# A change to a kernel

A Trainium2 kernel in raw Bass. Each change is traced through the code before it is run; then its result is given, and at the end why.

## The inputs

From the reference program:

~~~python
kernel_name = 'mk_perceiver_d1_seqx_r8_dd0bd0'
~~~

The reference program's inputs, by name, type and shape:

~~~text
x: float32 [32, 64, 128]
ctx_512: float32 [32, 1601, 64]
L0_xattn_ln1_g: float32 [128]
L0_xattn_ln1_b: float32 [128]
L0_xattn_ln2_g: float32 [128]
L0_xattn_ln2_b: float32 [128]
L0_xattn_a1_wq: float32 [16, 128, 32]
L0_xattn_a1_wk: float32 [16, 128, 32]
L0_xattn_a1_wv: float32 [16, 128, 32]
L0_xattn_a1_li1_w: float32 [512, 128]
L0_xattn_a1_li1_b: float32 [128]
L0_xattn_a1_lnx_g: float32 [128]
L0_xattn_a1_lnx_b: float32 [128]
L0_xattn_a1_lny_g: float32 [128]
L0_xattn_a1_lny_b: float32 [128]
L0_xattn_a1_ln3_g: float32 [128]
L0_xattn_a1_ln3_b: float32 [128]
L0_xattn_a1_li2_w: float32 [128, 512]
L0_xattn_a1_li2_b: float32 [512]
L0_xattn_a1_li3_w: float32 [512, 128]
L0_xattn_a1_li3_b: float32 [128]
L0_xattn_a2_wq: float32 [16, 128, 32]
L0_xattn_a2_wk: float32 [16, 64, 32]
L0_xattn_a2_wv: float32 [16, 64, 32]
L0_xattn_a2_li1_w: float32 [512, 128]
L0_xattn_a2_li1_b: float32 [128]
L0_xattn_a2_lnx_g: float32 [128]
L0_xattn_a2_lnx_b: float32 [128]
L0_xattn_a2_lny_g: float32 [64]
L0_xattn_a2_lny_b: float32 [64]
L0_xattn_a2_ln3_g: float32 [128]
L0_xattn_a2_ln3_b: float32 [128]
L0_xattn_a2_li2_w: float32 [128, 512]
L0_xattn_a2_li2_b: float32 [512]
L0_xattn_a2_li3_w: float32 [512, 128]
L0_xattn_a2_li3_b: float32 [128]
L0_attn_Wq: float32 [128, 128]
L0_attn_bq: float32 [128]
L0_attn_Wk1: float32 [128, 128]
L0_attn_bk1: float32 [128]
L0_attn_Wv: float32 [128, 128]
L0_attn_bv: float32 [128]
L0_attn_Wk2: float32 [128, 128]
L0_attn_bk2: float32 [128]
L0_attn_Wp: float32 [128, 128]
L0_attn_bp: float32 [128]
L0_ffn_shared_w1: float32 [256, 128]
L0_ffn_shared_w2: float32 [128, 256]
L0_ffn_expert_w1: float32 [8, 256, 128]
L0_ffn_expert_w2: float32 [8, 128, 256]
L0_ffn_router_w: float32 [8, 128]
L0_ffn_ln_gamma: float32 [128]
L0_ffn_ln_beta: float32 [128]
~~~

## The kernel

This version passes the check below. Parts that the changes do not touch are left out, as marked.

~~~python
from contextlib import ExitStack
import concourse.bass as bass
from concourse import mybir
F32 = mybir.dt.float32
F16 = mybir.dt.float16
ALU = mybir.AluOpType
ACT = mybir.ActivationFunctionType
AX = mybir.AxisListType
P = 128
B, S, C = 32, 64, 128
T, CY = 1601, 64
H, D = 16, 32
TOK = B * S
GROUPS = 4
GB = B // GROUPS
GT = GB * S // P
GN = GB * S
FF = 4 * C
FT = FF // P
# ... lines 20 to 28 left out
HB = 4
HS = H * S
class Chain:
    def __init__(self, eng, sem, base):
        self.eng, self.sem, self.base, self.n = eng, sem, base, 0
    def __call__(self, ins):
        self.n += 1
        ins.then_inc(self.sem, 1)
        self.eng.wait_ge(self.sem, self.base + self.n)
def spread(ap, shape):
    return ap.unsqueeze(len(ap.shape)).broadcast_to(shape)
def perceiver_kernel(nc, a, out):
    with ExitStack() as whole:
        def sb(name, shape, dt=F32, scope=whole):
            return scope.enter_context(nc.sbuf_tensor(name, shape, dt))
        ps = whole.enter_context(nc.psum_tensor("banks", [P, 8, 512], F32))
# ... lines 45 to 55 left out
        rows = ["xattn_ln1_g", "xattn_ln1_b", "xattn_ln2_g", "xattn_ln2_b", "xattn_a1_li1_b", "xattn_a1_li3_b",
# ... lines 57 to 62 left out
        w["query_fold"] = sb("query_fold", [P, H, 2, CY])
        w["value_fold"] = sb("value_fold", [P, H // 2, C])
# ... lines 65 to 67 left out
        w["before"] = sb("before", [P, P])
# ... lines 69 to 71 left out
        w["later"] = sb("later", [P, S])
# ... lines 73 to 75 left out
        w["s2"] = sb("s2", [P, NX])
        w["router"] = sb("router", [P, NE])
        w["iota_down"] = sb("iota_down", [P, NE])
# ... lines 79 to 86 stand in the diff
                latent_self_attention(nc, a, w, ps, lambda n, s, d=F32: sb("self_" + n, s, d, inner))
        w["attended"] = sb("attended", [P, B, 512])
        with ExitStack() as inner:
            cross_attention(nc, a, w, ps, lambda n, s, d=F32: sb("cross_" + n, s, d, inner))
        with ExitStack() as inner:
            finish_tokens(nc, a, out, w, ps, lambda n, s, d=F32: sb("fin_" + n, s, d, inner))
# ... lines 93 to 106 stand in the diff
        low2 = sb("low2", [P, NX, FE])
        half1 = sb("half1", [P, 2 * NX])
        half2 = sb("half2", [P, NX])
# ... lines 110 to 118 left out
        attn_in, ffn_in, vec_in, rest_in = sem("attn_in"), sem("ffn_in"), sem("vec_in"), sem("rest_in")
# ... lines 120 to 122 left out
        filled, by_act, by_dve = sem("filled"), sem("by_act"), sem("by_dve")
        attn_n = [0]
        ffn_n = [0]
        vec_n = [0]
# ... lines 127 to 141 stand in the diff
                sp.dma_start(x[:, :, :], a["x"].rearrange("(i b) s c -> (b s) i c", b=2)).then_inc(x_in, 16)
                for n in ("L0_xattn_ln1_g", "L0_xattn_ln1_b"):
                    sp.dma_start(w["row"][:, w["row_of"][n], :], a[n].partition_broadcast(P)).then_inc(ln1_in, 16)
# ... lines 145 to 153 stand in the diff
                sp.dma_start(w2[:, 1:, :], a["L0_ffn_expert_w2"].rearrange("e d f -> d e f")).then_inc(ffn_in, 16)
                sp.dma_start(router_rows[:, :], a["L0_ffn_router_w"]).then_inc(ffn_in, 16)
                ffn_n[0] = 80
                for n in ("a1", "a2"):
                    sp.dma_start(w["li2"][n][:, :], a[f"L0_xattn_{n}_li2_w"]).then_inc(rest_in, 16)
                    sp.dma_start(w["li3"][n][:, :, :], a[f"L0_xattn_{n}_li3_w"].rearrange("(k p) c -> p k c", p=P)).then_inc(rest_in, 16)
                    rest_n[0] += 32
                for k, n in enumerate(("Wq", "Wk1", "Wv", "Wk2")):
                    sp.dma_start(w["qkvz"][:, k, :], a["L0_attn_" + n]).then_inc(rest_in, 16)
                    rest_n[0] += 16
                sp.dma_start(w["wp"][:, :], a["L0_attn_Wp"]).then_inc(rest_in, 16)
                rest_n[0] += 16
                for n in ("a1", "a2"):
                    for f in range(FT):
                        src = a[f"L0_xattn_{n}_li2_b"][P * f:P * f + P]
                        sp.dma_start(w["li2_b"][n][:, f:f + 1], src.unsqueeze(1)).then_inc(rest_in, 16)
                        rest_n[0] += 16
                for n, i in w["row_of"].items():
                    if n in ("L0_xattn_ln1_g", "L0_xattn_ln1_b"):
                        continue
                    sp.dma_start(w["row"][:, i, :], a[n].partition_broadcast(P)).then_inc(rest_in, 16)
                    rest_n[0] += 16
                for k, n in enumerate(("bq", "bk1", "bv", "bk2")):
                    sp.dma_start(w["qkvz_b"][:, k, :], a["L0_attn_" + n].partition_broadcast(P)).then_inc(rest_in, 16)
                    rest_n[0] += 16
                sp.wait_ge(rest_in, rest_n[0])
            @block.scalar
            def _(act):
                for n, i in w["vec_of"].items():
                    src = a[n]
# ... lines 184 to 200 stand in the diff
                    elif kind == "value_fold":
                        dst = w["value_fold"][:, :, :].rearrange("p (q r) c -> p q r c", r=4)[:, :, k, :]
                        last = act.copy(dst, bank[:, 0:2 * C].rearrange("p (k c) -> p k c", k=2))
                    elif kind == "turn_x":
                        last = act.copy(w["xqT"][:, 4 * P * k:4 * P * k + 4 * P], bank)
                    elif kind == "router":
                        last = act.copy(w["router"][:, :], bank[:, 0:NE])
# ... lines 208 to 210 left out
                    last.then_inc(by_act, 1)
            @block.gpsimd
            def _(pool):
# ... lines 214 to 239 left out
                step(pool.memset(w["later"][:, :], 1.0))
                for p0 in (0, S):
# ... lines 242 to 247 stand in the diff
            def _(dve):
                step = Chain(dve, dve_steps, 0)
                dve.wait_ge(x_in, 16)
                step(norms.on_vector(dve, step, 0, 0, n0, x))
                dve.wait_ge(attn_in, attn_n[0])
# ... lines 253 to 257 left out
                def ternary(wide_w, low, scale, half, neg, n, width, done, scaled_too=False):
                    step(nc.vector.tensor_reduce(half[:, :], wide_w[:, :, :], AX.X, ALU.add, apply_absolute_value=True))
                    step(nc.vector.tensor_scalar(scale[:, :], half[:, :], 1.0 / width, MAGIC_MIN_SCALE, ALU.mult, ALU.max))
                    step(nc.vector.tensor_scalar(half[:, :], scale[:, :], 0.5, None, ALU.mult))
                    step(nc.vector.tensor_scalar(neg[:, :], scale[:, :], -0.5, None, ALU.mult))
                    step(nc.vector.tensor_tensor(low[:, :, :], wide_w[:, :, :], spread(neg[:, :], [P, n, width]), ALU.is_lt))
                    step(nc.vector.tensor_tensor(wide_w[:, :, :], wide_w[:, :, :], spread(half[:, :], [P, n, width]), ALU.is_gt))
                    last = nc.vector.tensor_tensor(wide_w[:, :, :], wide_w[:, :, :], low[:, :, :], ALU.subtract)
                    if scaled_too:
                        step(last)
# ... lines 268 to 274 stand in the diff
                    if kind == "turn_narrow":
                        raw = turned_raw[k]
                        step(nc.vector.tensor_copy(raw[:, :, :], bank[:, 0:4 * CY].rearrange("p (k c) -> p k c", k=4)))
                        for q in range(4):
                            for u in range(2 if k == "a2_wk" else 1):
                                dst = key_turned[:, q, u, :] if k == "a2_wk" else value_turned[:, q, :]
# ... lines 281 to 287 stand in the diff
                dve.wait_ge(ln1_in, 32)
                step(nc.vector.tensor_tensor(n0[:, :, :], n0[:, :, :], wide_row(w, "L0_xattn_ln1_g", NT), ALU.mult))
# ... lines 290 to 295 left out
            @block.tensor
            def _(pe):
                pe.wait_ge(attn_in, attn_n[0])
                pe.wait_ge(pool_steps, 2)
                ident = w["ident"]
                for n, (kind, k) in enumerate(items):
                    if n >= 4:
                        wait_taken(pe, n - 4)
                    bank = ps[:, n % 4, :]
                    four = bank.rearrange("p (k c) -> p k c", k=4)
# ... lines 306 to 321 left out
                    elif kind == "router":
                        pe.wait_ge(ffn_in, ffn_n[0])
                        last = nc.tensor.transpose(bank[:, 0:NE], router_rows[:, :], ident[0:NE, 0:NE])
                    elif kind == "turn_x":
                        pe.wait_ge(x_normed, 1)
                        for q in range(4):
                            last = nc.tensor.transpose(four[:, q, :], n0[:, 4 * k + q, :], ident[:, :])
                    elif kind in ("t1", "t2"):
                        pe.wait_ge(tern1 if kind == "t1" else tern2, 1)
                        src = w1[:, :, :] if kind == "t1" else w2[:, :, :].rearrange("p e (k f) -> p (e k) f", k=2)
# ... lines 332 to 350 stand in the diff
    def __init__(self, nc, sb, var_ready, rstd_ready, per, tag, tiles=GT):
        self.nc, self.per, self.var_ready, self.rstd_ready, self.tiles = nc, per, var_ready, rstd_ready, tiles
# ... lines 353 to 356 left out
    def moments(self, dve, step, src):
# ... lines 358 to 380 left out
def latent_self_attention(nc, a, w, ps, sb):
    with ExitStack() as ctx:
        sem = lambda n: ctx.enter_context(nc.semaphore("s_" + n))
        n0 = sb("n0", [P, GT, C])
        xo = sb("xo", [P, GT, C])
        x3 = sb("x3_group", [P, GT, C])
# ... lines 387 to 394 stand in the diff
        prob = sb("prob", [P, 2, H, S])
        probT = sb("probT", [P, 2, H // 2, P])
        hid = sb("hid", [P, FT, GN])
        dve_steps = sem("dve_steps")
        var_ready, rstd_ready = sem("var_ready"), sem("rstd_ready")
        xy_ready = sem("xy_ready")
# ... lines 401 to 406 stand in the diff
        NORMS = 3
# ... lines 408 to 442 stand in the diff
                with pool.Fori(0, GROUPS) as g:
                    for p in range(pairs):
                        pool.wait_ge(normed, g * pairs + (p + 1))
                        pool.tensor_tensor(prob[:, p % 2, :, :], prob[:, p % 2, :, :],
                                           w["later"][:, :].unsqueeze(1).broadcast_to([P, H, S]), ALU.mult).then_inc(masked, 1)
                    for k in range(NORMS):
                        norms.on_pool(pool, g, k, w["minus_half"])
            @block.vector
            def _(dve):
                tt = nc.vector.tensor_tensor
                four = lambda b: ps[:, b, :].rearrange("p (i c) -> p i c", i=GT)
                def attention(g, step):
                    step(tt(xo[:, :, :], w["x3"][:, bass.ds(g * GT, GT), :], wide_row(w, "L0_xattn_a1_li1_b"), ALU.add))
                    def shift(p):
                        dve.wait_ge(scored, g * pairs + (p + 1))
                        sc = ps[:, 2 * (p % 2):2 * (p % 2) + 2, :].rearrange("p k (h t) -> p (k h) t", t=S)
                        step(nc.vector.tensor_reduce(mx[:, p % 2, :], sc, AX.X, ALU.max))
                        if p >= 2:
                            dve.wait_ge(probs_turned, g * pairs + (p - 1))
                        tt(prob[:, p % 2, :, :], sc, spread(mx[:, p % 2, :], [P, H, S]), ALU.subtract).then_inc(shifted, 1)
                    def normalise(p):
                        dve.wait_ge(exped, g * pairs + (p + 1))
                        step(nc.vector.tensor_reduce(den[:, p % 2, :], prob[:, p % 2, :, :], AX.X, ALU.add))
                        step(nc.vector.reciprocal(rden[:, p % 2, :], den[:, p % 2, :]))
                        tt(prob[:, p % 2, :, :], prob[:, p % 2, :, :], spread(rden[:, p % 2, :], [P, H, S]), ALU.mult).then_inc(normed, 1)
# ... lines 468 to 477 stand in the diff
                            take(arg[0], x)
                        elif kind == "moments3":
                            dve.wait_ge(attended_pair, g * pairs + pairs)
                            step(tt(xo[:, :, :], xo[:, :, :], four(SUMS), ALU.add))
                            norms.moments(dve, step, xo)
                        elif kind == "apply3":
# ... lines 484 to 506 left out
                walk(FIRST, 0)
                with dve.Fori(0, GROUPS - 1) as g:
                    one_pass(g, SCHEDULE)
                one_pass(GROUPS - 1, LAST)
            @block.scalar
            def _(act):
                act.sem_inc(q_taken, 1)
                def features(x):
                    src = w["xqT"][:, bass.ds(x * GN, GN)]
# ... lines 516 to 525 stand in the diff
                            take(arg[0], x)
                        elif kind == "turn3":
                            act.wait_ge(n3_turned, g + 1)
                            act.activation(h3T[:, :], ps[:, TURN, :], ACT.Identity, scale=vec("a1_ln3_g"), bias=vec("a1_ln3_b")).then_inc(h3_ready, 1)
                        elif kind == "hid":
                            f = arg[0]
                            act.wait_ge(hid_filled, g * FT + (f + 1))
                            act.activation(hid[:, f, :], ps[:, HID + f % 2, :], ACT.Gelu, bias=w["li2_b"]["a1"][:, f:f + 1]).then_inc(hid_ready, 1)
                        elif kind == "turnq":
                            act.wait_ge(q_turned, g + 1)
                            act.activation(w["xqT"][:, bass.ds(g * GN, GN)], ps[:, TURN, :], ACT.Identity, scale=vec("a2_lnx_g"),
                                           bias=vec("a2_lnx_b")).then_inc(q_taken, 1)
# ... lines 538 to 554 stand in the diff
                features(0)
                walk(FIRST, 0)
                with act.Fori(0, GROUPS - 1) as g:
                    attention(g, False)
                    walk(SCHEDULE, g + 1, g)
                attention(GROUPS - 1, True)
                walk(LAST, GROUPS, GROUPS - 1)
                act.wait_ge(q_taken, GROUPS + 1)
            @block.tensor
            def _(pe):
                ident = w["ident"]
                def turn(src, done):
                    for i in range(GT):
                        last = nc.tensor.transpose(ps[:, TURN, P * i:P * i + P], src[:, i, :], ident[:, :])
                    last.then_inc(done, 1)
                def make(n, x, g=None):
                    if n == 0:
# ... lines 572 to 594 stand in the diff
                        if kind == "item":
                            make(arg[0], x, g)
                        elif kind == "turn3":
                            pe.wait_ge(n3_ready, g + 1)
                            pe.wait_ge(q_taken, g + 1)
                            turn(n0, n3_turned)
                        elif kind == "hid":
# ... lines 602 to 604 left out
                            if f >= 2:
                                pe.wait_ge(hid_ready, g * FT + (f - 1))
                            nc.tensor.matmul(ps[:, HID + f % 2, :], w["li2"]["a1"][:, P * f:P * f + P], h3T[:, :], start=True, stop=True).then_inc(hid_filled, 1)
                        elif kind == "mlp":
                            pe.wait_ge(hid_ready, g * FT + FT)
                            for i in range(GT):
                                for f in range(FT):
                                    last = nc.tensor.matmul(ps[:, SUMS, C * i:C * i + C], hid[:, f, P * i:P * i + P], w["li3"]["a1"][:, f, :],
                                                            start=(f == 0), stop=(f == FT - 1))
                            last.then_inc(mlp_done, 1)
                        elif kind == "turnq":
# ... lines 616 to 631 stand in the diff
                        pe.wait_ge(masked, g * pairs + (p + 1))
                        if p >= 1:
                            pe.wait_ge(probT_ready, g * pairs + p)
                        flat = prob[:, p % 2, :, :].rearrange("p (k j) t -> p k (j t)", j=2)
                        for k in range(H // 2):
# ... lines 637 to 655 stand in the diff
                    walk(SCHEDULE, g + 1, g)
                attention(GROUPS - 1)
                walk(LAST, GROUPS, GROUPS - 1)
def cross_attention(nc, a, w, ps, sb):
    RING, SCORE, SUM = 4, 0, 7
    with ExitStack() as ctx:
        sem = lambda n: ctx.enter_context(nc.semaphore("c_" + n))
# ... lines 663 to 686 left out
        scored, exp_done, summed, sum_out = sem("scored"), sem("exp_done"), sem("summed"), sem("sum_out")
# ... lines 688 to 694 left out
        rows = [("rows",)]
# ... lines 696 to 715 left out
        ITEMS = sum(len(s) for i in range(HB) for s in schedule(i, False))
        QUERIES, FIRST = 4 * (HB // 2), len(first)
        PASSES = B // HB
        class Ring:
            def __init__(self, base):
                self.base, self.n = base, 0
            def take(self):
                n = self.n
                self.n += 1
                return n
        def slot_of(x):
            return x % HB
        with nc.Block() as block:
            @block.sync
            def _(sp):
                def load(x, slot):
                    sp.wait_ge(raw_free, x + 1)
                    src = a["ctx_512"][bass.ds(x, 1), :, :].rearrange("o t c -> (o t) c")
                    sp.dma_start(raw[:, slot % 2, 0:TJ - 1, :], src[0:P * (TJ - 1), :].rearrange("(p j) c -> p j c", j=TJ - 1)).then_inc(raw_in[slot % 2], 16)
                    sp.dma_start(raw[0:TLAST, slot % 2, TJ - 1, :], src[P * (TJ - 1):T, :]).then_inc(raw_in[slot % 2], 16)
                def place_max(x, slot):
                    sp.wait_ge(rows_ready, x + 1)
                    sp.dma_start(q_hi[0:1, slot, :], max_rows[:, :]).then_inc(rows_in, 16)
# ... lines 739 to 751 left out
            def _(pool):
# ... lines 753 to 758 left out
                def normalise(x, slot):
# ... lines 760 to 779 left out
                def one_pass(g, last):
                    for i in range(HB if not last else HB - 2):
                        pool.wait_ge(summed, (g * HB + i) * TJ + 2)
# ... lines 783 to 788 left out
            def _(dve):
                copy = nc.vector.tensor_copy
# ... lines 791 to 800 left out
                def take(ring, item, x, slot):
                    n = ring.take()
                    bank = ps[:, RING + n % 3, :]
                    kind = item[0]
                    dve.wait_ge(ring_filled, ring.base + (n + 1))
                    if kind == "turn":
                        m = (P * 8, P * (TJ - 8))[item[1]]
                        last = copy(ctx_T[:, slot, P * 8 * item[1]:P * 8 * item[1] + m], bank.bitcast(F16)[:, 0:m])
                    elif kind == "query":
                        dve.wait_ge(hi_done, ring.queries + 1)
                        ring.queries += 1
                        k = item[1]
                        v = lambda t: t[:, slot:slot + 2, :].rearrange("p b (h s) -> p h b s", h=H)[:, 4 * k:4 * k + 4, :, :]
                        last = nc.vector.tensor_tensor(v(q_lo), bank.rearrange("p (h b s) -> p h b s", h=4, b=2), v(q_hi), ALU.subtract)
                    elif kind == "score":
                        last = nc.vector.tensor_reduce(part_max[:, item[1], item[2]:item[2] + 1], bank, AX.X, ALU.max)
                    elif kind == "rest":
                        q = item[1]
                        last = nc.vector.tensor_reduce(part_max[:, 4 * q:4 * q + 4, FULL], bank[:, 0:4 * REST].rearrange("p (k t) -> p k t", k=4),
                                                       AX.X, ALU.max)
                    else:
                        last = copy(max_rows[:, :], ps[0:H // 2, RING + n % 3, 0:P])
                    last.then_inc(ring_done, 1)
                    if kind == "rows":
                        dve.wait_ge(ring_done, ring.base + (n + 1))
                        dve.sem_inc(rows_ready, 1)
# ... lines 827 to 866 left out
            def _(act):
                act.sem_inc(exp_done, 2)
                act.sem_inc(sum_out, 1)
                def high(n, base, k, slot):
                    act.wait_ge(ring_filled, base + (n + 1))
                    v = q_hi[:, slot:slot + 2, :].rearrange("p b (h s) -> p h b s", h=H)[:, 4 * k:4 * k + 4, :, :]
                    act.copy(v, ps[:, RING + n % 3, :].rearrange("p (h b s) -> p h b s", h=4, b=2)).then_inc(hi_done, 1)
                def sums_out(x):
                    act.wait_ge(summed, x * TJ + (TJ + 2))
                    act.copy(w["attended"][:, bass.ds(x, 1), :].rearrange("p o n -> p (o n)"), ps[:, SUM, :]).then_inc(sum_out, 1)
# ... lines 877 to 879 left out
                def one_pass(g, last):
                    ring = Ring(g * ITEMS + FIRST)
                    for i in range(HB):
                        x = g * HB + i
                        for j, items in enumerate(schedule(i, last)):
                            t = x * TJ + j
                            act.wait_ge(scored, t + 1)
                            act.wait_ge(summed, t + 1)
# ... lines 888 to 901 left out
            def _(pe):
                pe.sem_inc(summed, 2)
                pe.sem_inc(parts_turned, 1)
                def put(ring, item, x, slot):
                    n = ring.take()
                    bank = ps[:, RING + n % 3, :]
# ... lines 908 to 919 left out
                            last = nc.tensor.matmul(bank[:, P * h:P * h + P], w["query_fold"][:, 4 * k + h, :, :].rearrange("p u c -> p (u c)"),
                                                    w["xqT"][:, bass.ds(x * S, 2 * S)], start=True, stop=True)
# ... lines 922 to 953 left out
                def tile_sum(x, i, j):
# ... lines 955 to 964 left out
                    last.then_inc(summed, 1)
# ... lines 966 to 983 left out
def finish_tokens(nc, a, out, w, ps, sb):
    with ExitStack() as ctx:
        sem = lambda n: ctx.enter_context(nc.semaphore("f_" + n))
        den = sb("den", [P, 2, B * 512 // P])
        both = sb("both", [P, P])
        out_bias = sb("out_bias", [P, 1, C])
        att = sb("att", [P, GB, H // 2, S])
# ... lines 991 to 996 left out
        hid = sb("hid", [P, FT, GN])
# ... lines 998 to 1004 left out
        pairs = spare[:, 0:4, :].rearrange("p (u k) (d c) -> p u (k d) c", u=2, c=C)
# ... lines 1006 to 1021 left out
        norm_ready, turned, nT_ready = sem("norm_ready"), sem("turned"), sem("nT_ready")
# ... lines 1023 to 1034 left out
        RING, SUMS, TURN = 4, 6, 7
# ... lines 1036 to 1050 left out
        before = [s for s in BODY if s[0] not in ("up", "down")]
        experts = [s for s in BODY if s[0] in ("up", "down")]
        with nc.Block() as block:
            @block.sync
            def _(sp):
                rows = [w["attended"][CY * half:CY * half + 1, :, :].rearrange("p b n -> p (b n)") for half in range(2)]
                for half in range(2):
                    sp.dma_start(den[:, half, :], rows[half]).then_inc(den_in, 16)
                sp.dma_start(x0[:, :, :], xv[:, 0:GT, :]).then_inc(x0_in, 16)
                sp.wait_ge(den_inv, 1)
                for half in range(2):
                    sp.dma_start(rows[half], den[:, half, :]).then_inc(inv_in, 16)
                def store(y):
                    sp.wait_ge(acc_done, y * NX + (NX + 2))
                    sp.dma_start(ov[:, bass.ds(y * GT, GT), :], acc[:, :, :]).then_inc(out_stored, 16)
                with sp.Fori(0, GROUPS - 1) as y:
                    sp.wait_ge(added_ready, y + 1)
# ... lines 1068 to 1106 left out
            def _(dve):
# ... lines 1108 to 1117 left out
                def walk(schedule, x, y=None):
                    step = Chain(dve, dve_steps, x * STEPS)
                    for kind, *arg in schedule:
# ... lines 1121 to 1162 left out
                        elif kind == "sum":
                            half = arg[1]
# ... lines 1165 to 1170 left out
                            if half == 1:
                                dve.wait_ge(sums_read, x * 4 * GT + (2 * n + 2))
                                dst = o1[:, n, :] if n < GT else o2[:, n - GT, :]
# ... lines 1174 to 1244 left out
            def _(pe):
# ... lines 1246 to 1248 left out
                    last = nc.tensor.matmul(ps[:, SUMS, 0:C], both[:, :], w["value_fold"][:, k, :], start=(k == 0), stop=(k == H // 2 - 1))
# ... lines 1250 to 1252 left out
                def walk(schedule, x, y=None):
                    for kind, *arg in schedule:
# ... lines 1255 to 1264 left out
                                    last = nc.tensor.matmul(ps[S * u:S * u + S, SUMS, C * n:C * n + C], att[:, 2 * n + u, k, :], w["value_fold"][:, k, :],
                                                            start=(k == 0), stop=(k == H // 2 - 1))
# ... lines 1267 to 1297 left out
                        elif kind == "sum":
                            half = arg[1]
# ... lines 1300 to 1347 left out
~~~

## The check

Each version is built for the chip and then run in the instruction-level simulator with its race detector on. The run must end, and the outputs must be finite and agree with the reference within bounds. A version can fail by a data race, a semaphore race, a deadlock, NaN or inf, wrong values, a read of memory that it has not written, or a refusal by the build. The simulator fills memory that was never written with NaN and refuses most reads of bytes that still belong to an earlier tile.

## Change 1, to the kernel above

~~~diff
--- before.py
+++ after.py
@@ -79,8 +79,10 @@
         w["x3"] = sb("x3", [P, TOK // P, C])
         w["xqT"] = sb("xqT", [P, TOK])
         with ExitStack() as scope:
-            w["key_fold"] = sb("key_fold", [P, H, C], F32, scope)
-            w["value_fold1"] = sb("value_fold1", [P, 2, H // 2, C], F32, scope)
+            w["a1"] = {n: sb(f"a1_{n}", [P, H, D], F32, scope) for n in ("wq", "wk", "wv")}
+            w["a1"]["li1"] = sb("a1_li1", [P, 4, C], F32, scope)
+            w["keys"] = sb("keys", [P, H // 4, GB, 4, S], F32, scope)
+            w["values"] = sb("values", [P, GB, H // 2, 2, D], F32, scope)
             with ExitStack() as inner:
                 prepare_weights(nc, a, w, ps, lambda n, s, d=F32: sb("prep_" + n, s, d, inner))
             with ExitStack() as inner:
@@ -93,14 +95,14 @@
 def prepare_weights(nc, a, w, ps, sb):
     with ExitStack() as ctx:
         sem = lambda n: ctx.enter_context(nc.semaphore("p_" + n))
-        wide = {n: sb(f"w_{n}", [P, H, D]) for n in ("a1_wq", "a1_wk", "a1_wv", "a2_wq")}
+        wide = {"a2_wq": sb("w_a2_wq", [P, H, D])}
         narrow = {n: sb(f"w_{n}", [CY, H, D]) for n in ("a2_wk", "a2_wv")}
         narrow_g = {n: sb(f"wg_{n}", [CY, H, D]) for n in ("a2_wk", "a2_wv")}
         turned = {n: sb(f"t_{n}", [P, 4, P]) for n in wide}
         turned_raw = {n: sb(f"tr_{n}", [P, 4, CY]) for n in narrow}
         key_turned = sb("key_turned", [P, 4, 2, CY])
         value_turned = sb("value_turned", [P, 4, CY])
-        li1 = {n: sb(f"li1_{n}", [P, 4, C]) for n in ("a1", "a2")}
+        li1 = sb("li1", [P, 4, C])
         w1 = sb("w1", [P, 2 * NX, C])
         w2 = sb("w2", [P, NX, FE])
         low1 = sb("low1", [P, 2 * NX, C])
@@ -127,15 +129,15 @@
         rest_n = [0]
         items = [("turn_wide", n) for n in wide] + [("turn_narrow", n) for n in narrow]
         items += [("value_bias", None)]
-        items += [(k, r) for r in range(4) for k in ("key_fold", "value_fold1", "query_fold", "value_fold")]
+        items += [(k, r) for r in range(4) for k in ("query_fold", "value_fold")]
         items += [("turn_x", q) for q in range(NT // 4)] + [("router", None)]
         items += [("t1", q) for q in range(5)] + [("t2", q) for q in range(5)]
-        NARROW = 3
-        assert [n for n, (kind, k) in enumerate(items) if kind in ("turn_narrow", "value_bias")] == [4, 5, 6]
+        by_vector = [kind in ("turn_narrow", "value_bias") for kind, k in items]
         def wait_taken(eng, n):
-            if n >= 4:
-                eng.wait_ge(by_dve, min(n - 3, NARROW))
-            eng.wait_ge(by_act, n + 1 if n < 4 else max(4, n + 1 - NARROW))
+            of_dve = sum(by_vector[:n + 1])
+            if of_dve:
+                eng.wait_ge(by_dve, of_dve)
+            eng.wait_ge(by_act, n + 1 - of_dve)
         with nc.Block() as block:
             @block.sync
             def _(sp):
@@ -145,9 +147,12 @@
                 for n, t in list(wide.items()) + list(narrow.items()):
                     sp.dma_start(t[:, :, :], a["L0_xattn_" + n].rearrange("h c d -> c h d")).then_inc(attn_in, 16)
                     attn_n[0] += 16
-                for n, t in li1.items():
-                    sp.dma_start(t[:, :, :], a[f"L0_xattn_{n}_li1_w"].rearrange("(k p) c -> p k c", p=P)).then_inc(attn_in, 16)
-                    attn_n[0] += 16
+                sp.dma_start(li1[:, :, :], a["L0_xattn_a2_li1_w"].rearrange("(k p) c -> p k c", p=P)).then_inc(attn_in, 16)
+                attn_n[0] += 16
+                for n in ("wq", "wk", "wv"):
+                    sp.dma_start(w["a1"][n][:, :, :], a["L0_xattn_a1_" + n].rearrange("h c d -> c h d")).then_inc(rest_in, 16)
+                sp.dma_start(w["a1"]["li1"][:, :, :], a["L0_xattn_a1_li1_w"].rearrange("(k p) c -> p k c", p=P)).then_inc(rest_in, 16)
+                rest_n[0] += 64
                 sp.dma_start(w1[:, 0:2, :], a["L0_ffn_shared_w1"].rearrange("(k p) d -> p k d", p=P)).then_inc(ffn_in, 16)
                 sp.dma_start(w1[:, 2:, :], a["L0_ffn_expert_w1"].rearrange("e (k p) d -> p (e k) d", p=P)).then_inc(ffn_in, 16)
                 sp.dma_start(w2[:, 0, :], a["L0_ffn_shared_w2"]).then_inc(ffn_in, 16)
@@ -184,17 +189,13 @@
                     act.dma_start(w["vec"][0:src.shape[0], i:i + 1], src.unsqueeze(1)).then_inc(vec_in, 16)
                     vec_n[0] += 16
                 for n, (kind, k) in enumerate(items):
-                    if n in (4, 5, 6):
+                    if by_vector[n]:
                         continue
                     act.wait_ge(filled, n + 1)
                     bank = ps[:, n % 4, :]
                     four = bank.rearrange("p (k c) -> p k c", k=4)
                     if kind == "turn_wide":
                         last = act.copy(turned[k][:, :, :], four)
-                    elif kind == "key_fold":
-                        last = act.copy(w["key_fold"][:, :, :].rearrange("p (q r) c -> p q r c", r=4)[:, :, k, :], four)
-                    elif kind == "value_fold1":
-                        last = act.copy(w["value_fold1"][:, k % 2, k // 2::2, :], four)
                     elif kind == "query_fold":
                         dst = w["query_fold"][:, :, :, :].rearrange("p (q r) u c -> p q r (u c)", r=4)[:, :, k, :]
                         last = act.copy(dst, four)
@@ -242,6 +243,8 @@
                     v = w["later"][p0:p0 + S, :]
                     step(pool.affine_select(out=v, in_=v, compare_op=ALU.is_ge, fill=0.0, base=-1,
                                             pattern=[[1, S]], channel_multiplier=-1))
+                step(pool.memset(w["keys"][:, :, :, :, :], 0.0))
+                step(pool.memset(w["values"][:, :, :, :, :], 0.0))
                 for e in range(NE):
                     step(pool.memset(w["iota_down"][:, e:e + 1], float(NE - e)))
             @block.vector
@@ -268,7 +271,7 @@
                         last = nc.vector.tensor_tensor(wide_w[:, :, :], wide_w[:, :, :], spread(scale[:, :], [P, n, width]), ALU.mult)
                     last.then_inc(done, 1)
                 for n, (kind, k) in enumerate(items):
-                    if n not in (4, 5, 6):
+                    if not by_vector[n]:
                         continue
                     dve.wait_ge(filled, n + 1)
                     bank = ps[:, n % 4, :]
@@ -281,7 +284,7 @@
                                 last = nc.vector.tensor_scalar(dst, raw[:, q, :], raw[:, q, 0:1],
                                                                QUERY_SCALE if k == "a2_wk" else 1.0, ALU.subtract, ALU.mult)
                     else:
-                        dve.wait_ge(by_dve, n - 4)
+                        dve.wait_ge(by_dve, 2)
                         last = nc.vector.tensor_copy(value_turned[:, :, 0], bank[:, 0:4])
                     last.then_inc(by_dve, 1)
                 step(norms.on_vector(dve, step, 0, 1, n0, n0))
@@ -332,19 +335,15 @@
                         for q in range(min(4, 2 * NX - 4 * k)):
                             last = nc.tensor.transpose(four[:, q, :], src[:, 4 * k + q, :], ident[:, :])
                     else:
-                        wait_taken(pe, 6)
+                        wait_taken(pe, 3)
                         for q in range(4):
                             rows = slice(r0, r0 + D)
-                            if kind == "key_fold":
-                                o, l, r = four[:, q, :], turned["a1_wk"][rows, q, :], turned["a1_wq"][rows, q, :]
-                            elif kind == "value_fold1":
-                                o, l, r = four[:, q, :], turned["a1_wv"][rows, q, :], li1["a1"][rows, q, :]
-                            elif kind == "query_fold":
+                            if kind == "query_fold":
                                 o, l = four[:, q, :], turned["a2_wq"][rows, q, :]
                                 r = key_turned[rows, q, :, :].rearrange("p u c -> p (u c)")
                             else:
                                 o = ps[CY * (q // 2):CY * (q // 2) + CY, n % 4, C * (q % 2):C * (q % 2) + C]
-                                l, r = value_turned[rows, q, :], li1["a2"][rows, q, :]
+                                l, r = value_turned[rows, q, :], li1[rows, q, :]
                             last = nc.tensor.matmul(o, l, r, start=True, stop=True)
                     last.then_inc(filled, 1)
 class Norms:
@@ -387,8 +386,9 @@
         xnT = sb("xnT", [P, GN])
         ynT = sb("ynT", [P, GN])
         h3T = sb("h3T", [P, GN])
-        keys = sb("keys", [P, GB, H, S])
-        values = sb("values", [P, GB, H // 2, C])
+        keys, values = w["keys"], w["values"]
+        queries = sb("queries", [P, H // 4, GN])
+        att = sb("att", [P, 2, H // 4, P])
         mx = sb("mx", [P, 2, H])
         den = sb("den", [P, 2, H])
         rden = sb("rden", [P, 2, H])
@@ -401,6 +401,7 @@
         items_filled, items_by_act, items_by_dve = sem("items_filled"), sem("items_by_act"), sem("items_by_dve")
         scored, shifted, exped, normed, masked = (sem("scored"), sem("shifted"), sem("exped"), sem("normed"), sem("masked"))
         probs_turned, probT_ready, attended_pair = sem("probs_turned"), sem("probT_ready"), sem("attended_pair")
+        summed, att_ready = sem("summed"), sem("att_ready")
         n3_ready, n3_turned, h3_ready = sem("n3_ready"), sem("n3_turned"), sem("h3_ready")
         hid_filled, hid_ready, mlp_done = sem("hid_filled"), sem("hid_ready"), sem("mlp_done")
         x3_ready, q_normed, q_turned, q_taken = sem("x3_ready"), sem("q_normed"), sem("q_turned"), sem("q_taken")
@@ -408,35 +409,31 @@
         norms = Norms(nc, sb, var_ready, rstd_ready, NORMS, "s")
         STEPS = 23
         pairs = GT
-        KEYS = H
-        ITEMS = KEYS + 2 * GB
+        QUERY, KEY, VALUE, ITEMS = 0, 4, 8, 12
         TURN, SUMS = 7, 6
         HID = 4
         vec = lambda n: w["vec"][:, w["vec_of"]["L0_xattn_" + n]:w["vec_of"]["L0_xattn_" + n] + 1]
         item = lambda *ns: [("item", n) for n in range(*ns)]
-        SCHEDULE = [("moments3",)] + item(0, 6) + [("apply3",)] + item(6, 7) + [("turn3",)] + item(7, 8) + [("hid", f) for f in range(FT)] + [("mlp",)]
-        SCHEDULE += [("moments4",)] + item(8, 12) + [("apply4",), ("moments5",)] + item(12, 15) + [("apply5",), ("turnq",)] + item(15, KEYS)
+        SCHEDULE = [("moments3",)] + item(0, 4) + [("apply3",)] + item(4, 6) + [("turn3",)] + item(6, 7) + [("hid", f) for f in range(FT)]
+        SCHEDULE += item(7, 8) + [("mlp",), ("moments4",)] + item(8, 10) + [("apply4",), ("moments5",)] + item(10, 12) + [("apply5",), ("turnq",)]
         LAST = [s for s in SCHEDULE if s[0] != "item"]
-        FIRST = item(0, KEYS)
-        stage = lambda kind, p: [(kind, p)]
-        ON_PE = stage("scores", 0) + stage("scores", 1) + item(16, 24) + stage("probs", 0) + stage("scores", 2) + item(24, 28)
-        ON_PE += stage("probs", 1) + stage("scores", 3) + item(28, ITEMS) + stage("sums", 0) + stage("sums", 1) + stage("probs", 2)
-        ON_PE += stage("probs", 3) + stage("sums", 2) + stage("sums", 3)
-        ON_DVE = stage("shift", 0) + stage("shift", 1) + stage("normalise", 0) + stage("normalise", 1)
-        ON_DVE += stage("shift", 2) + stage("normalise", 2) + stage("shift", 3) + stage("normalise", 3)
-        ON_ACT = stage("exp", 0) + item(16, 18) + stage("exp", 1) + item(18, 24) + stage("out", 0) + item(24, 26) + stage("exp", 2)
-        ON_ACT += item(26, 28) + stage("out", 1) + item(28, 30) + stage("exp", 3) + item(30, ITEMS) + stage("features", 0) + stage("out", 2) + stage("out", 3)
-        BY_DVE = KEYS // 2
-        BY_ACT = ITEMS - BY_DVE
-        assert GT == 4 and ITEMS == 32
-        def item_bank(n):
-            return n % 4 if n < KEYS else 6 + n % 2
-        def item_out(n):
-            bank = ps[:, item_bank(n), :]
-            if n < KEYS:
-                return keys[:, :, n, :], bank.rearrange("p (b t) -> p b t", b=GB)
-            m = n - KEYS
-            return values[:, m // 2, 4 * (m % 2):4 * (m % 2) + 4, :], bank.rearrange("p (h c) -> p h c", h=4)
+        FIRST = item(0, ITEMS)
+        order = lambda text: [(stage.rstrip("0123"), int(stage[-1])) for stage in text.split()]
+        ON_PE = order("scores0 scores1 probs0 scores2 probs1 scores3 sums0 probs2 sums1 out0 probs3 sums2 out1 sums3 out2 out3")
+        ON_DVE = order("shift0 shift1 normalise0 normalise1 shift2 normalise2 shift3 normalise3")
+        ON_ACT = order("exp0 exp1 probs0 exp2 probs1 exp3 features0 att0 probs2 att1 probs3 att2 att3")
+        assert GT == 4
+        def item_parts(n):
+            bank = n % 4
+            if n < KEY:
+                return [[(queries[S * h:S * h + S, n, :], ps[S * h:S * h + S, bank, :])] for h in range(2)]
+            if n < VALUE:
+                block = lambda r: (keys[D * r:D * r + D, n - KEY, :, r, :], ps[D * r:D * r + D, bank, :].rearrange("p (b t) -> p b t", b=GB))
+                return [[block(0), block(1)], [block(2), block(3)]]
+            rows = lambda j: slice(S * j, S * j + S)
+            m = 2 * (n - VALUE)
+            return [[(values[rows(j), m + u, :, j, :], ps[rows(j), bank, 256 * u:256 * u + 256].rearrange("p (k d) -> p k d", d=D)) for u in range(2)]
+                    for j in range(2)]
         with nc.Block() as block:
             @block.gpsimd
             def _(pool):
@@ -468,10 +465,10 @@
                     for kind, n in ON_DVE:
                         (shift if kind == "shift" else normalise)(n)
                 def take(n, x):
-                    if n < KEYS and n % 2 == 1:
-                        dve.wait_ge(items_filled, x * ITEMS + (n + 1))
-                        dst, src = item_out(n)
-                        nc.vector.tensor_copy(dst, src).then_inc(items_by_dve, 1)
+                    dve.wait_ge(items_filled, x * ITEMS + (n + 1))
+                    for dst, src in item_parts(n)[1]:
+                        last = nc.vector.tensor_copy(dst, src)
+                    last.then_inc(items_by_dve, 1)
                 def walk(schedule, x, g=None, step=None):
                     for kind, *arg in schedule:
                         if kind == "item":
@@ -516,10 +513,10 @@
                     act.activation(xnT[:, :], src, ACT.Identity, scale=vec("a1_lnx_g"), bias=vec("a1_lnx_b")).then_inc(xy_ready, 1)
                     act.activation(ynT[:, :], src, ACT.Identity, scale=vec("a1_lny_g"), bias=vec("a1_lny_b")).then_inc(xy_ready, 1)
                 def take(n, x):
-                    if n >= KEYS or n % 2 == 0:
-                        act.wait_ge(items_filled, x * ITEMS + (n + 1))
-                        dst, src = item_out(n)
-                        act.copy(dst, src).then_inc(items_by_act, 1)
+                    act.wait_ge(items_filled, x * ITEMS + (n + 1))
+                    for dst, src in item_parts(n)[0]:
+                        last = act.copy(dst, src)
+                    last.then_inc(items_by_act, 1)
                 def walk(schedule, x, g=None):
                     for kind, *arg in schedule:
                         if kind == "item":
@@ -538,17 +535,20 @@
                 def turn_out(g, p):
                     act.wait_ge(probs_turned, g * pairs + (p + 1))
                     if p >= 2:
-                        act.wait_ge(attended_pair, g * pairs + (p - 1))
+                        act.wait_ge(summed, g * pairs + (p - 1))
                     act.copy(probT[:, p % 2, :, :], ps[:, HID:HID + 2, :].rearrange("p k (h s) -> p (k h) s", s=P)).then_inc(probT_ready, 1)
                 def attention(g, last):
                     for kind, n in ON_ACT:
-                        if kind == "item":
-                            take(n, g)
-                        elif kind == "exp":
+                        if kind == "exp":
                             act.wait_ge(shifted, g * pairs + (n + 1))
                             act.activation(prob[:, n % 2, :, :], prob[:, n % 2, :, :], ACT.Exp, scale=SCORE_SCALE).then_inc(exped, 1)
-                        elif kind == "out":
+                        elif kind == "probs":
                             turn_out(g, n)
+                        elif kind == "att":
+                            act.wait_ge(summed, g * pairs + (n + 1))
+                            if n >= 2:
+                                act.wait_ge(attended_pair, g * pairs + (n - 1))
+                            act.copy(att[:, n % 2, :, :], ps[:, TURN, :].rearrange("p (k s) -> p k s", s=P)).then_inc(att_ready, 1)
                         elif not last:
                             act.wait_ge(items_filled, g * ITEMS + ITEMS)
                             features(g + 1)
@@ -572,23 +572,18 @@
                         pe.wait_ge(xy_ready, x * 2 + 2)
                         if g is not None:
                             pe.wait_ge(shifted, g * pairs + pairs)
-                    if 4 <= n < KEYS:
-                        if n % 2 == 0:
-                            pe.wait_ge(items_by_act, x * BY_ACT + (n // 2 - 1))
-                        else:
-                            pe.wait_ge(items_by_dve, x * BY_DVE + (n // 2 - 1))
-                    if n == KEYS:
-                        pe.wait_ge(q_taken, x + 1)
-                    if n >= KEYS + 2:
-                        pe.wait_ge(items_by_act, x * BY_ACT + (BY_DVE + n - KEYS - 1))
-                    if n < KEYS:
-                        last = nc.tensor.matmul(ps[:, item_bank(n), :], w["key_fold"][:, n, :], ynT[:, :], start=True, stop=True)
+                    if n >= 4:
+                        pe.wait_ge(items_by_act, x * ITEMS + (n - 3))
+                        pe.wait_ge(items_by_dve, x * ITEMS + (n - 3))
+                    if n < VALUE:
+                        weights = w["a1"]["wq" if n < KEY else "wk"][:, 4 * (n % 4):4 * (n % 4) + 4, :].rearrange("p h d -> p (h d)")
+                        last = nc.tensor.matmul(ps[:, n % 4, :], weights, (xnT if n < KEY else ynT)[:, :], start=True, stop=True)
                     else:
-                        b, half = (n - KEYS) // 2, n % 2
-                        for par in range(2):
-                            last = nc.tensor.matmul(ps[S * par:S * par + S, item_bank(n), :], ynT[:, S * b:S * b + S],
-                                                    w["value_fold1"][:, par, 4 * half:4 * half + 4, :].rearrange("p h c -> p (h c)"),
-                                                    start=True, stop=True)
+                        for u in range(2):
+                            b = 2 * (n - VALUE) + u
+                            for j in range(2):
+                                last = nc.tensor.matmul(ps[S * j:S * j + S, n % 4, 256 * u:256 * u + 256], ynT[:, S * b:S * b + S],
+                                                        w["a1"]["wv"][:, j::2, :], start=True, stop=True)
                     last.then_inc(items_filled, 1)
                 def walk(schedule, x, g=None):
                     for kind, *arg in schedule:
@@ -616,16 +611,16 @@
                             pe.wait_ge(q_normed, g + 1)
                             turn(n0, q_turned)
                 def attention(g):
-                    pe.wait_ge(items_by_act, g * BY_ACT + (KEYS - BY_DVE))
-                    pe.wait_ge(items_by_dve, g * BY_DVE + BY_DVE)
+                    pe.wait_ge(items_by_act, g * ITEMS + ITEMS)
+                    pe.wait_ge(items_by_dve, g * ITEMS + ITEMS)
                     def scores(p):
                         if p >= 2:
                             pe.wait_ge(shifted, g * pairs + (p - 1))
-                        for half in range(2):
+                        for q in range(H // 4):
                             for u in range(2):
                                 b = 2 * p + u
-                                last = nc.tensor.matmul(ps[S * u:S * u + S, 2 * (p % 2) + half, :], xnT[:, S * b:S * b + S],
-                                                        keys[:, b, 8 * half:8 * half + 8, :].rearrange("p h t -> p (h t)"),
+                                last = nc.tensor.matmul(ps[S * u:S * u + S, 2 * (p % 2) + q // 2, 256 * (q % 2):256 * (q % 2) + 256],
+                                                        queries[:, q, S * b:S * b + S], keys[:, q, b, :, :].rearrange("p h t -> p (h t)"),
                                                         start=True, stop=True)
                         last.then_inc(scored, 1)
                     def turn_probs(p):
@@ -637,19 +632,25 @@
                             last = nc.tensor.transpose(ps[:, HID + k // 4, P * (k % 4):P * (k % 4) + P], flat[:, k, :], ident[:, :])
                         last.then_inc(probs_turned, 1)
                     def sums(p):
+                        pe.wait_ge(probT_ready, g * pairs + (p + 1))
                         if p == 0:
-                            pe.wait_ge(items_by_act, g * BY_ACT + BY_ACT)
-                        pe.wait_ge(probT_ready, g * pairs + (p + 1))
+                            pe.wait_ge(q_taken, g + 1)
+                        else:
+                            pe.wait_ge(att_ready, g * pairs + p)
                         for k in range(H // 2):
                             for u in range(2):
-                                last = nc.tensor.matmul(ps[S * u:S * u + S, SUMS, C * p:C * p + C], probT[:, p % 2, k, S * u:S * u + S],
-                                                        values[:, 2 * p + u, k, :], start=(k == 0), stop=(k == H // 2 - 1))
+                                last = nc.tensor.matmul(ps[S * (k % 2):S * (k % 2) + S, TURN, P * (k // 2) + S * u:P * (k // 2) + S * u + S],
+                                                        values[:, 2 * p + u, k, :, :].rearrange("p j d -> p (j d)"),
+                                                        probT[:, p % 2, k, S * u:S * u + S], start=True, stop=True)
+                        last.then_inc(summed, 1)
+                    def project(p):
+                        pe.wait_ge(att_ready, g * pairs + (p + 1))
+                        for q in range(H // 4):
+                            last = nc.tensor.matmul(ps[:, SUMS, C * p:C * p + C], att[:, p % 2, q, :], w["a1"]["li1"][:, q, :],
+                                                    start=(q == 0), stop=(q == H // 4 - 1))
                         last.then_inc(attended_pair, 1)
                     for kind, n in ON_PE:
-                        if kind == "item":
-                            make(n, g)
-                        else:
-                            dict(scores=scores, probs=turn_probs, sums=sums)[kind](n)
+                        dict(scores=scores, probs=turn_probs, sums=sums, out=project)[kind](n)
                 walk(FIRST, 0)
                 with pe.Fori(0, GROUPS - 1) as g:
                     attention(g)
~~~

### Trace

1. Hunks in order.
- Scope: `key_fold`, `value_fold1` go; `w["a1"]` (wq, wk, wv, li1), `w["keys"]`, `w["values"]` come.
- Prep buffers: `wide` keeps only `a2_wq`, and `li1` is one tile.
- Items: two of four fold kinds go; `by_vector` and `wait_taken` are rewritten.
- Sync: the a1 weights move to `rest_in`, +64.
- ACT, DVE and PE item loops follow; the pool gains two memsets.
- Self attention: `queries`, `att`, semaphores `summed` and `att_ready`, 12 items on banks 0-3, new stage orders, block-structured scores, sums into bank 7, projection into bank 6.

2. Prep counting. `items` is now 0 `turn_wide`, 1 and 2 `turn_narrow`, 3 `value_bias`, then 8 folds, 4 `turn_x`, router, t1, t2. `wait_taken(0)`: no DVE count, by_act 1. `wait_taken(3)`: by_dve 3, by_act 1. `wait_taken(4)`: by_dve 3, by_act 2, and item 4 is indeed ACT's second. Later items use n-2, also right. The folds wait `wait_taken(pe, 3)`: this covers `turned["a2_wq"]` (ACT 1), `key_turned` and `value_turned` (DVE 1-3). `dve.wait_ge(by_dve, 2)` equals the old n-4 at n=6. The PE code for `value_bias` is left out; at its old index 6 the bank wait covered only item 2, so any further wait for its operands must have stood in unseen lines.

3. Who writes the new weights? Four DMAs into `rest_in`, `rest_n[0] += 64`, and `sp.wait_ge(rest_in, rest_n[0])` ends the sync program before the block closes. First readers are in the next block. `attn_n` drops with its DMAs, since it is counted per issue. Closed.

4. Do the memsets disturb `pool_steps`? They stand after `later`; PE's visible `pool_steps` wait is 2, before them. They zero `keys` [P,4,8,4,64] and `values` [P,8,8,2,32], each a contiguous SBUF tile with four free dims, the count of the 4-D layout in the Trainium skill's SBUF page. Later copies write only the block places, so the zeros last for all groups.

5. Space. Scope bytes per partition: 3*2048 + 2048 + 32768 + 16384 = 57344 against 16384, up 40960. Prep loses 6144 + 6144 + 2048 = 14336, so the prep peak rises 26624. Self loses 65536 and gains 8192 + 4096, so its peak falls. The full prep total needs left-out tiles; the visible ones (the ternary tiles and lows about 36 KiB, x and n0 16 KiB, and so on) suggest some room, but it cannot be formed exactly.

6. Item values. Query n: lhsT wq heads 4n..4n+3 [128,128], rhs `xnT` [128,512], result row 32r+d is head 4n+r. ACT copies partitions 0-63, DVE 64-127. Key n: rows 32r..32r+31 go to `keys[..., n-4, :, r, :]`; ACT takes r=0,1 and DVE r=2,3. Value n=8: b=0,1; n=11: b=6,7. rhs `wv[:, j::2, :]` gives heads 2k+j, 256 columns, landing at partitions 64j, columns 256u. The copy puts V_b of head 2k+j in `values[64j.., b, k, j, :]`. All starts are at 0, 32, 64 or 96.

7. Is the rhs `wv[:, j::2, :]` legal unflattened? It has partition step one row and two free dims [8, step 64][32]; 256 fp32 columns fit half a bank. The output is written two-dimensional with the same 256 elements. A shape check of the builder is the remaining doubt; no line shows one.

8. ACT and DVE read one item bank at once. Do they collide? Queries: quadrants 0-1 against 2-3. Keys the same. Values: j=0 is partitions 0-63, j=1 is 64-127. The Trainium skill's PSUM page says different quadrants of one bank run clean. Closed by quadrant.

9. Bank reuse. Item n≥4 waits both counters at x*12 + (n-3): n=4 needs 1, item 0 taken; n=11 needs 8, item 7 taken. Each `take` increments once on its last copy, and each queue is strict FIFO. At x=g+1, item 0 waits `shifted` g*4+4, so DVE has read all score banks. `attention` waits 12 more on both, so scores(0) finds banks 0 and 1 read and operands complete.

10. WAR on operands. `features(g+1)` waits `items_filled` g*12+12; only items read `xnT` and `ynT` now, as scores read `queries`. Takes of group g+1 overwrite `queries`, `keys`, `values` after an item's fill, and that matmul stands behind scores and sums of g on PE, where matmuls complete in program order. Closed.

11. Scores and sums. q=3, r=2: bank 2*(p%2)+1, column 256+128, head 8+4+2 = 14 = 4*3+2; DVE's `p (k h) t` view agrees. The block zeros cancel other heads. Sums: lhsT rows (j t), columns (j d); rhs `probT` rows (j t); out [64,64] at partitions 64*(k%2), column 128*(k//2)+64u. k=5, j=1, d=0: partition 96, chunk 2, index 2*128+96 = 352 = 11*32, head 11. `li1` is `(k p) c -> p k c`, so projection matches. Every sum matmul has `start=True` and no accumulation; each projection group q=0..3 finishes before the next p opens in bank 6, so cleared bits harm nothing.

12. Waits in attention, run by hand. PE scores0, scores1; DVE shift0, shift1; ACT exp0, exp1; DVE normalises; pool masks; PE probs0; ACT probs0; scores2 (shifted 1); shift2 needs probs_turned 1, met. probs1 needs probT_ready 1, met; scores3 needs shifted 2; sums0 needs probT_ready 1 and q_taken g+1. ACT exp3, features, att0 (summed 1). PE probs2 needs probT_ready 2, then sums1 needs att_ready 1; out0 the same. ACT probs2 (turned 3, summed 1), att1 (summed 2). PE probs3 needs probT_ready 3; sums2 att_ready 2; out1. ACT probs3 (turned 4, summed 2), att2 (summed 3, attended_pair 1). sums3 needs probT_ready 4, att_ready 3; out2; att3 (summed 4, attended_pair 2); out3 needs att_ready 4. No cycle.

13. Banks 4-7. Bank 7: sums(p) waits the previous `att` copy; turn3 follows out3, which waited att_ready 4; sums0 waits the last turnq copy. Bank 6: out0 of g+1 follows turnq of g, which waited `q_normed`, after DVE's moments4. Banks 4-5: hid follows sums3, which waited probT_ready 4; probs0 of the next group follows mlp, which waited all `hid_ready`. `att` and `probT` slots for p=0,1 of the next group are ordered through PE increments after out3.

14. The walk. DVE, ACT and PE go through the same SCHEDULE order: items 4-5 need takes 0-1, item 6 take 2, items 10-11 takes 6-7, all earlier in every list. `moments3` waits attended_pair g*4+4, now raised by `project`. `take` uses no `step`, so STEPS=23 holds. LAST drops items consistently.

15. Weighing: no fault was found on any schedule. The riskiest new access is sums into bank 7, shared with the turns; `pe.wait_ge(q_taken, g + 1)` and `pe.wait_ge(att_ready, g * pairs + p)` close it. Residual doubts are the prep space total and the strided three-dimensional rhs. The forecast is a pass.

Verdict before the run: it passes the check (chance of passing: 81 in 100).

### Result

The version passed the check.

## Why change 1 passed

A near version failed with a data race:

~~~text
PsumBankConflict: PSUM bank conflict (core 0): Activation READ(banks) and the earlier DVE READ(banks) both use PSUM bank 0, partitions 0-31, and nothing orders them: the earlier instruction is DVE instruction #182 and engine Activation is only synchronized with DVE instructions through #181.
Prior Instruction I-705 : DVE TensorCopy wait:S[s_items_filled]>=1 out=[dt.float32@self_queries_set+256:[[2048, 128], [1, 256]]] in=[dt.float32@banks_set+256:[[4096, 128], [1, 256]]]  update:S[s_items_by_dve]++1
[cut]
~~~

From that version to this one:

~~~diff
--- before.py
+++ after.py
@@ -427,5 +427,5 @@
             bank = n % 4
             if n < KEY:
-                return [[(queries[:, n, h * (GN // 2):h * (GN // 2) + GN // 2], ps[:, bank, h * (GN // 2):h * (GN // 2) + GN // 2])] for h in range(2)]
+                return [[(queries[S * h:S * h + S, n, :], ps[S * h:S * h + S, bank, :])] for h in range(2)]
             if n < VALUE:
                 block = lambda r: (keys[D * r:D * r + D, n - KEY, :, r, :], ps[D * r:D * r + D, bank, :].rearrange("p (b t) -> p b t", b=GB))
~~~

The easiest place to break is the new sharing of one item bank. In `take`, ACT copies `item_parts(n)[0]` and DVE copies `item_parts(n)[1]`, both after the same wait on `items_filled` and with no wait on each other.

What keeps them apart is `ps[S * h:S * h + S, bank, :]`: with S=64, ACT reads partitions 0-63 (quadrants 0-1) and DVE 64-127 (quadrants 2-3). Key items split at the same partition through `block(0), block(1)` and `block(2), block(3)`, and value items through `rows(j)`.

The near version cut query items by column, `h * (GN // 2)`. The message names DVE I-705 reading 128 partitions, 256 elements from `banks_set+256`, waiting only on `s_items_filled>=1`. An Activation read of the same bank 0 meets it on partitions 0-31. The columns were disjoint, but bank and quadrant were shared.

The rule comes from the message and the Trainium skill's PSUM page: two engines, reads against reads included, must not use one bank × quadrant unordered. On a chip that page gives wrong data and error 1004 for overlapping reads; not run here.

The trace in hindsight. The forecast was right. Step 8 decided it: it asked whether ACT and DVE collide on one item bank and closed it by quadrant, exactly what the near version lost. Recounting confirms 57344, 40960 and 26624 bytes, head 14, index 352, and the waits of step 12.

Step 2 rested on unseen lines for the `value_bias` wait, and step 5 could not form the prep total. Step 13 partly relied on left-out DVE lines for bank 6. The pass settles for the checker the prep space and step 7's unflattened `wv[:, j::2, :]`.

To carry over. When two engines share the copy-out of one PSUM bank after the same wait, check that the split is by whole 32-partition quadrants; disjoint columns do not separate them, even when both only read.
